# A change to a kernel

A Trainium2 kernel in raw Bass. Each change is traced through the code before it is run; then its result is given, and at the end why.

## The inputs

From the reference program:

~~~python
kernel_name = 'mk_gnn_preln_d2_gnn_r32_c0e4cc'
~~~

The reference program's inputs, by name, type and shape:

~~~text
x: float32 [3125, 256]
src: int32 [53125]
dst: int32 [53125]
edge_type_16: int32 [53125]
L0_gnn_U: float32 [4, 256, 16]
L0_gnn_Dmat: float32 [256, 256]
L0_gnn_head_w: float32 [4]
L1_gnn_relvectors: float32 [16, 256]
L1_gnn_w_ih: float32 [768, 256]
L1_gnn_w_hh: float32 [768, 256]
L1_gnn_b_ih: float32 [768]
L1_gnn_b_hh: float32 [768]
~~~

## The kernel

This version passes the check below. Parts that the changes do not touch are left out, as marked.

~~~python
import concourse.bass as bass
from concourse import mybir
from contextlib import ExitStack
FRONT = 192
PAD_NODE = 1 << 20
WINDOW = 125
TILES = 18
BIG = 1.0e30
HALO_EDGES = 128
FEW = 5
def gnn_kernel(nc, x, edges, U, Dmat, head_w, rel, w_ih, w_hh, b_ih, b_hh, out):
    fp32, int32, bf16 = mybir.dt.float32, mybir.dt.int32, mybir.dt.bfloat16
    ALU, ACT = mybir.AluOpType, mybir.ActivationFunctionType
    AXX = mybir.AxisListType.X
    N, D = x.shape
    K, _, R = U.shape
    KR = K * R
    RELS = rel.shape[0]
    G3 = w_ih.shape[0]
    W, C = WINDOW, TILES
    NW = N // W
    SPAN = C * 128
    EP = edges.shape[1]
    E = EP - FRONT - SPAN - 256
    EF = E // W
    CH = D // 128
    HALO = 3 * HALO_EDGES + 2
    BLOCKS = -(-E // SPAN)
# ... lines 29 to 32 left out
    B, BW = N // FEW, W // FEW
# ... lines 34 to 36 left out
    assert N == NW * W and NW % 4 == 1 and BLOCKS <= NW and E == EF * W and C == CHUNKS[-1][1]
    ctx = ExitStack()
    with ctx:
        def sb(name, shape, dt=fp32):
            return ctx.enter_context(nc.sbuf_tensor(name, shape, dt))
# ... lines 42 to 47 stand in the diff
        xs = sb("xs", [W, NW, D])
        zus = sb("zus", [W, NW, KR])
        wide = sb("wide", [128, NW * D])
        PACK = KR + 3 * (RELS + 1)
        cnt_rows = sb("cnt_rows", [PACK, N])
        cnt3 = cnt_rows[:, :].bitcast(bf16)[:, 0:N]
# ... lines 54 to 56 left out
        ident = sb("ident", [128, 128])
# ... lines 58 to 64 left out
        wihT = sb("wihT", [128, CH, G3])
        whhT = sb("whhT", [128, CH, G3])
        relw = sb("relw", [PACK, 4 * D])
        relw3 = relw[:, :].bitcast(bf16)[:, 0:4 * D]
# ... lines 69 to 72 left out
        def part(p, at, n, dt=fp32):
            v = SH[0:p, at:at + n]
            return v if dt == fp32 else v.bitcast(dt)
# ... lines 76 to 100 left out
        Ds, DD, Us, hn, hTs, junk, junk2 = carve(setup, (128, 128, 128, W, 128, W, W),
                                                  ((CH, D), (CH, D), (CH, KR), (2, D), (2, CH * W), EF, EF))
# ... lines 103 to 107 left out
        prod, V, cut = carve(layer, (128, 128, K * C), (C * KR, (C, SUMS), (2, HALO)))
        cntT, h2T, redT, rz, nn, dd, outs, redS = carve(layer, (KR + RELS + 1, 128, 128, W, W, W, W, W),
# ... lines 110 to 116 stand in the diff
        bad = sb("bad", [1, 5])
        general = sb("general", [1, 1], int32)
# ... lines 119 to 130 left out
        low_col = sb("low_col", [128, B], bf16)
        key_col = sb("key_col", [128, B], bf16)
        iota_b = sb("iota_b", [128, W], bf16)
# ... lines 134 to 168 left out
        lows = [narrow(oh[:, 1, :]), narrow(oh[:, 0, :])]
        keys = [narrow(part(128, SPAN, SPAN)), narrow(part(128, 0, SPAN))]
        many = [narrow(zus[:, :, :].rearrange("p t n -> p (t n)")), narrow(part(W, 2 * SPAN, SPAN))]
# ... lines 172 to 187 left out
        stat = sb("stat", [W, 6])
        mvw = sb("mvw", [W, 2])
# ... lines 190 to 195 stand in the diff
        l_dst = sem("l_dst")
        l_x = [sem(f"l_x{i}") for i in range(5)]
# ... lines 198 to 202 left out
        l_h2 = [sem(f"l_h2{h}") for h in range(2)]
        st_zu = sem("st_zu")
        st_h2 = sem("st_h2")
        st_out = sem("st_out")
# ... lines 207 to 212 stand in the diff
        p_relw = sem("p_relw")
        g_zs = [[sem(f"g_zs{h}{c}") for c in range(3)] for h in range(2)]
# ... lines 215 to 273 left out
        lows_made = sem("lows_made")
        keys_made = sem("keys_made")
        many_made = sem("many_made")
        many_kept = sem("many_kept")
        sum_made = sem("sum_made")
        sum_kept = sem("sum_kept")
        sum_turned = sem("sum_turned")
# ... lines 281 to 289 left out
        cnt_kept = sem("cnt_kept")
# ... lines 291 to 298 left out
        V_made = sem("V_made")
# ... lines 300 to 311 left out
        h2_made = sem("h2_made")
        red_made = sem("red_made")
        red_kept = sem("red_kept")
        h2T_made = sem("h2T_made")
        h2T_kept = sem("h2T_kept")
        cntT_kept = sem("cntT_kept")
        gates_made = sem("gates_made")
        rz_made = sem("rz_made")
        nn_pre = sem("nn_pre")
        nn_made = sem("nn_made")
# ... lines 322 to 343 left out
        any_agg_made = many_made
        any_agg_kept = many_kept
        any_red_made = sum_made
        any_red_kept = sum_kept
# ... lines 348 to 353 stand in the diff
        GROUPS_OF_FIVES = -(-BW // 4)
        def fives(g):
            return 4 * g, min(4 * g + 4, BW)
# ... lines 357 to 368 left out
        def load_rows(eng, a, b, loaded):
            with eng.Fori(a, b) as t:
                first = eng.value_load(starts[0:1, bass.ds(t, 1)], min_val=0, max_val=E)
                rows = edges[0, bass.ds(first + FRONT, SPAN)]
                eng.dma_start(rows_i[:, bass.ds(t * 128, 128)],
                              bass.AP(edges.tensor, rows.offset, [[EP, 3], [128, C], [1, 128]])).then_inc(loaded, 16)
# ... lines 375 to 386 left out
        def _(sp):
            for off, to, loaded in ((0, dcur, l_dst), (1, dnext, l_next), (HALO_EDGES + 1, dfar, l_next)):
                sp.dma_start(to, edges[1, FRONT + off:FRONT + off + E].rearrange("(p f) -> p f", p=W)).then_inc(loaded, 16)
# ... lines 390 to 398 left out
            def load_window(t, h):
                first = sp.value_load(starts[0:1, bass.ds(t, 1)], min_val=0, max_val=E)
                one = edges[1, bass.ds(first + FRONT, SPAN)]
                sp.dma_start(dst_bc[h], bass.AP(edges.tensor, one.offset, [[0, W], [1, SPAN]])).then_inc(l_bc[h], 16)
# ... lines 403 to 405 left out
            for i in range(5):
                a, b = i * NW // 5, (i + 1) * NW // 5
                sp.wait_ge(v_zu, b + CREDIT)
# ... lines 409 to 415 left out
            def store_h2(t, h):
                sp.wait_ge(h2_made, t + 1)
                sp.dma_start(h2_table[bass.ds(t * W, W), :], h2s[:, h, :]).then_inc(st_h2, 16)
                sp.wait_ge(st_h2, 16 * (t + 1))
                sp.sem_inc(h2s_free, 1)
            def prefetch(t, h):
                sp.wait_ge(oht_made, t + 1)
                sp.wait_ge(cut_raw, t + 1)
                load_window(t + 2, h)
# ... lines 425 to 431 stand in the diff
                    sp.dma_start(relw3[KR + m * RELS:KR + (m + 1) * RELS, :], low3[:, m, :]).then_inc(l_bias, 16)
                    sp.dma_start(relw3[KR + 3 * RELS + m:KR + 3 * RELS + m + 1, :], bias3[:, m, :]).then_inc(l_bias, 16)
            def load_h2(t, h):
                sp.dma_start(h2s[:, h, :], h2_table[bass.ds(t * W, W), :]).then_inc(l_h2[h], 16)
            def out_window(t, h):
                sp.wait_ge(out_made, t + 1)
                sp.dma_start(out[bass.ds(t * W, W), :], outs[:, h, :]).then_inc(st_out, 16)
                sp.wait_ge(st_out, 16 * (t + 1))
                sp.sem_inc(outs_free, 1)
            def turn(t, h):
                out_window(t, h)
                load_h2(t + 2, h)
            def place_relations():
                sp.wait_ge(v_bias, 3)
                sp.wait_ge(a_relw, 2)
                sp.dma_start(relw[KR:KR + RELS, :], relw_low[:, :]).then_inc(l_bias, 16)
                sp.dma_start(relw[KR + RELS:KR + RELS + 1, :], bfull[:, :]).then_inc(l_bias, 16)
            def second_layer():
                load_h2(0, 0)
                load_h2(1, 1)
                for t in range(NW - 2):
                    turn(t, t % 2)
                out_window(NW - 2, 1)
                out_window(NW - 1, 0)
                sp.wait_ge(st_out, 16 * NW)
            def windowed():
                load_window(0, 0)
                load_window(1, 1)
# ... lines 460 to 470 stand in the diff
                for n, to in enumerate((src_col[:, 0:BLOCKS, :], any_dst_i, any_kind_i)):
                    sp.dma_start(to, edges[n, FRONT:FRONT + BLOCKS * SPAN].rearrange(
                        "(q p j) -> p q j", p=128, j=C)).then_inc(any_in, 16)
                with sp.Fori(0, BLOCKS) as q:
                    sp.wait_ge(any_L_made, q + 1 + FREE)
                    sp.dma_start(logit_table[:, bass.ds(q * SPAN, SPAN)].rearrange("k (p j) -> p k j", j=C),
                                 any_L[:, bass.ds(q * K * C, K * C)].rearrange("p (k j) -> p k j", k=K)).then_inc(any_L_out, 16)
                sp.wait_ge(any_L_out, 16 * BLOCKS)
                with sp.Fori(0, BLOCKS) as q:
                    sp.wait_ge(any_row_used, q * K + FREE)
                    one = edges[1, bass.ds(q * SPAN + FRONT, SPAN)]
                    sp.dma_start(any_dst_row, bass.AP(edges.tensor, one.offset, [[0, W], [1, SPAN]])).then_inc(l_any_dst, 16)
                    for k in range(K):
# ... lines 484 to 486 left out
                        sp.dma_start(any_row, bass.AP(logit_table.tensor, one.offset, [[0, W], [1, SPAN]])).then_inc(l_any_row, 16)
# ... lines 488 to 498 left out
        def _(pool):
            nc.gpsimd.iota(win_first[:, :], pattern=[[W, NW]], base=0, channel_multiplier=0,
                           allow_small_or_imprecise_dtypes=True).then_inc(c_first, 1)
            nc.gpsimd.memset(ident[:, :], 0.0).then_inc(c_pool, 1)
# ... lines 503 to 520 left out
            def source_rows(t, i, h):
                if t % GRP == 0:
                    pool.wait_ge(a_col, 3 * (t // GRP) + 1)
                if t >= 2:
                    pool.wait_ge(V_made, t - 1 + CREDIT)
# ... lines 526 to 534 left out
            def block_gather(q, n, index, table, to):
                nc.gpsimd.tensor_copy(sidx[:, n % 2, :], index[:, bass.ds(q * C, C)]).then_inc(any_idx, 1)
                def rows():
# ... lines 538 to 595 left out
        def _(dve):
# ... lines 597 to 679 left out
            def turn_h(t, h):
                dve.wait_ge(p_hT, t + 1 + CREDIT)
# ... lines 682 to 698 left out
            nc.vector.scalar_tensor_tensor(bad[:, 2:3], bad[:, 1:2], float(SPAN), bad[:, 0:1], ALU.is_gt, ALU.add).then_inc(v_chk, 1)
# ... lines 700 to 702 left out
            nc.vector.tensor_tensor(bad[:, 4:5], bad[:, 2:3], bad[:, 3:4], ALU.add).then_inc(v_chk, 1)
# ... lines 704 to 708 left out
            nc.vector.tensor_scalar(hst[:, 1:2], hst[:, 0:1], -1.0, None, ALU.mult).then_inc(v_head, 1)
# ... lines 710 to 715 left out
            nc.vector.tensor_scalar(VV[:, :, :], VV[:, :, :], 0.25, None, ALU.mult).then_inc(v_gd, 1)
            dve.wait_ge(v_gd, 4)
            dve.wait_ge(c_ident, 1)
            for c in range(CH):
                d = VV[:, c, c * 128:(c + 1) * 128]
                nc.vector.scalar_tensor_tensor(d, ident[:, :], 0.5, d, ALU.mult, ALU.add).then_inc(v_gd, 1)
# ... lines 722 to 731 left out
            nc.vector.tensor_tensor(hst[:, 5:6], hst[:, 4:5], hst[:, 2:3], ALU.mult).then_inc(v_head, 1)
            dve.wait_ge(v_head, 5)
            dve.wait_ge(p_gd, 4)
            nc.vector.tensor_scalar(UV[:, :], ps(4, KR, 0, D), hst[:, 5:6], None, ALU.mult).then_inc(v_head, 1)
            def one_hots(t, h):
                in0 = iota_w[:, 0:W].unsqueeze(1).broadcast_to([128, C, W])
                if t:
                    dve.wait_ge(targets_made, t)
                    col = ps(3, 128, 3 * 128, 3 * 128 + C)
                else:
                    col = dst_col[:, 0, :]
                col = col.unsqueeze(2).broadcast_to([128, C, W])
                o = oh[:, h, :].rearrange("p (j w) -> p j w", j=C)
                nc.vector.scalar_tensor_tensor(o, in0, win_first[:, bass.ds(t, 1)], col, ALU.add,
# ... lines 746 to 762 stand in the diff
                    dve.wait_ge(last_third, t)
                nc.vector.tensor_tensor(rem[:, :], h2s[:, h, :], thirds(t)[:, 0, :], ALU.subtract).then_inc(rem_made, 1)
# ... lines 765 to 782 left out
            def relation_one_hots(t):
                kc = flat(kind_col[:, :, :], t, C).unsqueeze(2).broadcast_to([128, C, RELS])
                io = iota_w[:, 0:RELS].unsqueeze(1).broadcast_to([128, C, RELS])
                nc.vector.tensor_tensor(V[:, :, KR + K:SUMS], io, kc, ALU.is_equal).then_inc(ohk_made, 1)
            def logits(t, i, h, c):
# ... lines 788 to 790 left out
                nc.vector.tensor_tensor(prod[:, a * KR:b * KR], zs[h][:, a * KR:b * KR], ps(c, 128, 0, (b - a) * KR),
                                        ALU.mult).then_inc(prod_made, 1)
                dve.wait_ge(prod_made, 3 * t + c + 1)
                nc.vector.tensor_reduce(L[:, 1 + a:1 + b, :],
                                        prod[:, a * KR:b * KR].rearrange("p (j k r) -> p j k r", k=K, r=R),
                                        AXX, ALU.add).then_inc(L_made, 1)
            def biases():
                dve.wait_ge(l_gru, 16 * 5)
                nc.vector.tensor_tensor(bfull[:, 0:2 * D], brow[:, 0, 0:2 * D], brow[:, 1, 0:2 * D], ALU.add).then_inc(v_bias, 1)
# ... lines 800 to 808 left out
            def scan(t, h):
                dve.wait_ge(LT_made, t + 1)
                dve.wait_ge(cut_made, t + 1)
                nc.vector.tensor_tensor_scan(runs[:, 0, :], cutf[:, h, 1:2 * HALO_EDGES + 1], ps(3, K * C, 0, 256), -BIG,
                                             ALU.add, ALU.max).then_inc(runs_made, 1)
                nc.vector.tensor_tensor_scan(runs[:, 1, ::-1], cutf[:, h, HALO_EDGES + 2:HALO][:, ::-1],
                                             ps(3, K * C, 128, 384)[:, ::-1],
                                             -BIG, ALU.add, ALU.max).then_inc(runs_made, 1)
# ... lines 817 to 825 left out
            def weigh_rows(t, h):
                dve.wait_ge(P_made, t + 1)
                nc.vector.tensor_tensor(V[:, :, 0:KR].rearrange("p j (k r) -> p j k r", k=K),
# ... lines 829 to 831 left out
                                        ALU.mult).then_inc(V_made, 1)
# ... lines 833 to 869 left out
            def weigh(t, sums):
                nc.vector.tensor_scalar(den[:, 0, :], sums[:, KR:KR + K], 1e-16, None, ALU.add).then_inc(den_made, 1)
# ... lines 872 to 874 left out
                nc.vector.tensor_tensor(means[:, 0:KR].rearrange("p (k r) -> p k r", k=K),
                                        sums[:, 0:KR].rearrange("p (k r) -> p k r", k=K),
                                        den[:, 1, :].unsqueeze(2).broadcast_to([W, K, R]), ALU.mult).then_inc(means_made, 1)
                nc.vector.tensor_copy(means[:, KR:KR + 3 * RELS].rearrange("p (m r) -> p m r", m=3),
                                      sums[:, KR + K:SUMS].unsqueeze(1).broadcast_to([W, 3, RELS])).then_inc(means_made, 1)
            def keep_means(t):
                dve.wait_ge(turned_made, t + 1)
                dve.wait_ge(cnt_kept, t + 1)
                nc.vector.tensor_copy(meansT[:, :], ps(4, PACK, 0, W)).then_inc(meansT_made, 1)
            def renew(t):
# ... lines 885 to 888 left out
                nc.vector.tensor_tensor(xt, xt, tmp[:, :], ALU.add).then_inc(x1_made, 1)
# ... lines 890 to 894 left out
                nc.vector.bn_aggr(mvw[:, :], stat[:, :]).then_inc(var_made, 1)
            def shift(t):
# ... lines 897 to 915 stand in the diff
                nc.vector.tensor_tensor(dd[:, :], dd[:, :], rz[:, h, D:2 * D], ALU.mult).then_inc(mix, 1)
                dve.wait_ge(mix, 3 * t + 2)
                nc.vector.tensor_tensor(dd[:, :], dd[:, :], nn[:, :], ALU.add).then_inc(mix, 1)
                dve.wait_ge(mix, 3 * t + 3)
                dve.wait_ge(outs_free, t + 1)
                nc.vector.tensor_tensor(outs[:, h, :], dd[:, :], flat(xs[:, :, :], t, D), ALU.add).then_inc(out_made, 1)
            def windowed():
# ... lines 923 to 930 left out
                overlapped(attend)
                shift(NW - 1)
# ... lines 933 to 938 stand in the diff
                col = flat(dst_col[:, :, :], q, C).unsqueeze(2).broadcast_to([128, C, W])
                nc.vector.scalar_tensor_tensor(oh[:, 0, :].rearrange("p (j w) -> p j w", j=C), in0,
                                               win_first[:, bass.ds(t, 1)], col, ALU.add, ALU.is_equal).then_inc(any_oh, 1)
            def by_blocks():
# ... lines 943 to 949 left out
                nc.vector.tensor_scalar(any_near, dst_col[:, 0:BLOCKS, :].rearrange("p q j -> p (q j)"), float(N - 1),
# ... lines 951 to 956 left out
                with dve.Fori(0, BLOCKS) as q:
                    dve.wait_ge(any_g, 16 * 2 * C * (q + 1))
                    nc.vector.tensor_tensor(prod[:, :], zs[0], zs[1], ALU.mult).then_inc(any_prod, 1)
                    dve.wait_ge(any_prod, q + 1)
                    nc.vector.tensor_reduce(any_L[:, bass.ds(q * K * C, K * C)].rearrange("p (k j) -> p j k", k=K),
                                            prod[:, :].rearrange("p (j k r) -> p j k r", k=K, r=R),
                                            AXX, ALU.add).then_inc(any_L_made, 1)
                dve.wait_ge(any_zero, 2)
                with dve.Fori(0, BLOCKS) as q:
                    dve.wait_ge(l_any_dst, 16 * (q + 1))
                    for k in range(K):
                        dve.wait_ge(l_any_row, 16 * (q * K + k + 1))
                        dve.nop(nofuse=True)
                        with dve.Fori(0, NW) as t:
                            n = (q * K + k) * NW + t
                            nc.vector.tensor_scalar(any_mask, any_dst_row, node_id[0:W, bass.ds(t, 1)], BIG,
                                                    ALU.is_equal, ALU.mult).then_inc(any_masks, 1)
                            dve.wait_ge(any_masks, 2 * n + 1)
                            nc.vector.scalar_tensor_tensor(any_masked, any_mask, BIG, any_row, ALU.subtract,
                                                           ALU.add).then_inc(any_masks, 1)
# ... lines 977 to 984 left out
                with dve.Fori(0, BLOCKS) as q:
# ... lines 986 to 993 left out
                    nc.vector.tensor_tensor(V[:, :, 0:KR].rearrange("p j (k r) -> p j k r", k=K),
                                            zs[0].rearrange("p (j k r) -> p j k r", k=K, r=R),
                                            V[:, :, KR:KR + K].unsqueeze(3).broadcast_to([128, C, K, R]),
                                            ALU.mult).then_inc(any_V, 1)
                    kc = flat(kind_col[:, :, :], q, C).unsqueeze(2).broadcast_to([128, C, RELS])
                    io = iota_w[:, 0:RELS].unsqueeze(1).broadcast_to([128, C, RELS])
                    nc.vector.tensor_tensor(V[:, :, KR + K:SUMS], io, kc, ALU.is_equal).then_inc(any_ohk, 1)
# ... lines 1001 to 1041 left out
        def _(act):
# ... lines 1043 to 1053 left out
            nc.scalar.activation(unfit[:, :, :], unfit[:, :, :], ACT.Relu, accum_out=misfits[:, :]).then_inc(a_misfit, 1)
# ... lines 1055 to 1070 left out
            def keep_columns(g):
# ... lines 1072 to 1074 left out
                for n, to in enumerate((src_col, dst_col, kind_col)):
                    nc.scalar.activation(to[:, a:b, :], v[:, :, n, :], ACT.Copy).then_inc(a_col, 1)
            a, b = GROUPS[0]
            act.wait_ge(l_rows[0], 16 * b)
            nc.scalar.activation(rows_f[:, 0:b * 128], rows_i[:, 0:b * 128], ACT.Copy).then_inc(a_rowf, 1)
# ... lines 1080 to 1083 left out
            def keep_keys():
                act.wait_ge(p_keys, 1)
                for to, b, at in ((key_col, 0, 0), (low_col, 1, W)):
                    nc.scalar.activation(to[:, 0:4 * W], ps(b, 128, 0, 4 * W), ACT.Copy).then_inc(a_keys, 1)
                    nc.scalar.activation(to[:, 4 * W:5 * W], ps(2, 128, at, at + W), ACT.Copy).then_inc(a_keys, 1)
# ... lines 1089 to 1091 left out
            def keep_weights(groups=range(8)):
                for g in groups:
                    n, c, half = g // 4, g // 2 % 2, g % 2
                    act.wait_ge(p_wT, g + 1)
                    to = (wihT, whhT)[n]
                    nc.scalar.activation(to[:, c, half * G3 // 2:(half + 1) * G3 // 2], ps((7, 3)[g % 2], 128, 0, G3 // 2),
                                         ACT.Copy).then_inc(a_wT, 1)
            def keep_relations():
                act.wait_ge(p_relT, 1)
                nc.scalar.activation(relT[:, :], ps(5, 128, 0, CH * RELS), ACT.Copy).then_inc(a_relT, 1)
                act.wait_ge(p_relw, 1)
                nc.scalar.activation(relw_low[:, 0:2 * D], ps(7, RELS, 0, 2 * D), ACT.Copy).then_inc(a_relw, 1)
                nc.scalar.activation(relw_low[:, 2 * D:3 * D], ps(4, RELS, 0, D), ACT.Copy).then_inc(a_relw, 1)
            act.sem_inc(h2s_free, CREDIT)
            act.sem_inc(cnt_kept, 1)
            def cuts(t, h):
                act.wait_ge(cut_raw, t + 1)
                nc.scalar.activation(cutf[:, h, 1:HALO], cut[:, h, 1:HALO], ACT.Copy, scale=-BIG).then_inc(cut_made, 1)
            def attend(t, i, h, first, last):
# ... lines 1111 to 1114 left out
                if not last:
                    targets(t + 1)
# ... lines 1117 to 1128 stand in the diff
                        keep_many(0, g)
# ... lines 1130 to 1135 stand in the diff
                    act.wait_ge(zd_made[2], t)
                away = dst_bc[h].bitcast(fp32)
# ... lines 1138 to 1140 left out
            def targets(t):
                nc.scalar.activation(ps(3, 128, 3 * 128, 3 * 128 + C), dst_col[:, t, :], ACT.Copy).then_inc(targets_made, 1)
# ... lines 1143 to 1148 left out
            def keep_turned(t):
                act.wait_ge(hrow_turned, t + 1)
                nc.scalar.activation(hTw, ps(5, 128, 0, CH * W), ACT.Copy).then_inc(hTw_kept, 1)
            def pack_counts(t):
                act.wait_ge(meansT_made, t + 1)
                nc.scalar.activation(cnt3[KR:, t * W:(t + 1) * W], meansT[KR:, :], ACT.Copy).then_inc(cnt_kept, 1)
            def keep_counts(t):
                act.wait_ge(meansT_made, t + 1)
                act.nop(nofuse=True)
                nc.scalar.activation(cnt_rows[KR:KR + RELS, bass.ds(t * W, W)], meansT[KR:KR + RELS, :],
                                     ACT.Copy).then_inc(cnt_kept, 1)
            def first_of_rows(t):
                if t == 0:
                    act.wait_ge(l_bias, 96)
                nc.scalar.activation(thirds(t)[:, 0, :], flat(xs[:, :, :], t, D), ACT.Relu, bias=rsw[:, 2:3],
                                     scale=rsw[:, 1:2]).then_inc(first_third, 1)
            def second_of_rows(t):
                act.wait_ge(rem_made, t + 1)
                nc.scalar.activation(thirds(t)[:, 1, :], rem[:, :], ACT.Copy).then_inc(second_third, 1)
            def keep_many(t, g):
                a, b = fives(g)
                if t == 0 and g == 0:
                    act.wait_ge(zu3_made, 5 * NW)
                elif t == 1 and g == 0:
                    act.wait_ge(zd_made[2], NW)
                elif g == 0:
# ... lines 1175 to 1181 stand in the diff
                nc.scalar.activation(rsw[:, 0:1], mvw[:, 1:2], ACT.Ln, bias=eps_col[0:W, :]).then_inc(ln_made, 1)
                act.wait_ge(ln_made, 2 * t + 1)
                nc.scalar.activation(rsw[:, 1:2], rsw[:, 0:1], ACT.Exp, scale=-0.5).then_inc(ln_made, 1)
                act.wait_ge(h2s_free, t + 1)
                act.wait_ge(rsw_made, t + 1)
                act.nop(nofuse=True)
# ... lines 1188 to 1200 stand in the diff
                keep_rows(t)
            def keep_rows(t):
                act.wait_ge(h2T_made, t + 1)
                nc.scalar.activation(h2T[:, :], ps(6, 128, 0, CH * W), ACT.Copy).then_inc(h2T_kept, 1)
            def update(t, h, sums):
                keep_own(t, h)
                act.wait_ge(red_made, t + 1)
                act.nop(nofuse=True)
                for c in range(CH):
                    nc.scalar.activation(redT[:, c * W:(c + 1) * W], sums[c], ACT.Copy).then_inc(red_kept, 1)
                gates(t, h)
            def gates(t, h):
                act.wait_ge(gates_made, t + 1)
                nc.scalar.activation(rz[:, h, :], ps((4, 2)[h], W, 0, 2 * D), ACT.Sigmoid).then_inc(rz_made, 1)
                act.wait_ge(nn_pre, 2 * t + 2)
                nc.scalar.activation(nn[:, :], nn[:, :], ACT.Tanh).then_inc(nn_made, 1)
            def windowed():
# ... lines 1218 to 1220 left out
                keep_weights()
                keep_relations()
# ... lines 1223 to 1231 stand in the diff
                keep_relations()
                with act.Fori(0, BLOCKS) as q:
# ... lines 1234 to 1248 left out
                act.wait_ge(cnt_kept, NW + 1)
# ... lines 1250 to 1253 left out
        def _(pe):
            pe.sem_inc(p_hT, CREDIT)
            mm, tr = nc.tensor.matmul, nc.tensor.transpose
            pe.wait_ge(c_few, 3)
            pe.wait_ge(v_diag, 2)
            mm(ps(6, W, 0, W), all_ones, last_diag, start=True, stop=True).then_inc(p_last, 1)
# ... lines 1260 to 1262 left out
            mm(ps(7, 1, 0, NW), ones[0:W, :], cnt[:, :], start=True, stop=True).then_inc(p_tot, 1)
            pe.wait_ge(a_misfit, 1)
            mm(ps(5, 1, 0, 1), ones[0:W, :], misfits[:, :], start=True, stop=True).then_inc(p_flag, 1)
            pe.wait_ge(v_over, 1)
            mm(ps(6, 1, 0, FIVES), ones[0:W, :], over[:, :], start=True, stop=True).then_inc(p_over, 1)
# ... lines 1268 to 1303 left out
            pe.wait_ge(v_zu, NW + CREDIT)
# ... lines 1305 to 1325 left out
            def turn_weights(groups=range(8)):
                pe.wait_ge(l_gru, 16 * 5)
                for g in groups:
# ... lines 1329 to 1331 left out
                    for m in range(WC // 2):
                        last = tr(ps((7, 3)[g % 2], 128, m * 128, (m + 1) * 128),
                                  wrow[:, n * WC + half * WC // 2 + m, c * 128:(c + 1) * 128], ident[:, :])
                    last.then_inc(p_wT, 1)
            def relation_products():
                for c in range(CH):
                    last = tr(ps(5, 128, c * RELS, (c + 1) * RELS), rels[:, c * 128:(c + 1) * 128], ident[0:RELS, 0:RELS])
# ... lines 1339 to 1341 left out
                for b, lo, hi in ((7, 0, 2 * D), (4, 2 * D, 3 * D)):
                    for c in range(CH):
                        last = mm(ps(b, RELS, 0, hi - lo), relT[:, c * RELS:(c + 1) * RELS], wihT[:, c, lo:hi],
                                  start=c == 0, stop=c == CH - 1)
                last.then_inc(p_relw, 1)
                pe.wait_ge(a_relw, 2)
            def target_rows(t):
# ... lines 1349 to 1354 stand in the diff
                                      zu3[:, m, :], start=m == 0, stop=m == 2)
                    last.then_inc(zd_made[c], 1)
            def turn_logits(t):
                pe.wait_ge(L_made, 3 * t + 3)
                for s in range(3):
                    last = tr(ps(3, K * C, s * 128, (s + 1) * 128), L[:, s:s + C, :].rearrange("p j k -> p (j k)"), ident[:, :])
                last.then_inc(LT_made, 1)
            def turn_most(t):
                pe.wait_ge(segmax_made, t + 1)
                tr(ps(4, 128, 0, K * C), segmax[:, :], ident[0:K * C, 0:K * C]).then_inc(mT_made, 1)
            def attend(t, h, ahead):
# ... lines 1366 to 1368 left out
                if ahead:
# ... lines 1370 to 1372 left out
                pe.wait_ge(P_kept, t + 1)
                pe.wait_ge(V_made, t + 1 + CREDIT)
# ... lines 1375 to 1380 stand in the diff
                    for g in range(GROUPS_OF_FIVES):
                        count_pairs(0, g)
                turn_means(t)
                if ahead:
                    turn_most(t + 1)
# ... lines 1386 to 1391 stand in the diff
                    last = tr(ps(5, 128, c * W, (c + 1) * W), hrow[:, c * 128:(c + 1) * 128], ident[0:W, 0:W])
                last.then_inc(hrow_turned, 1)
            def dense_part(t):
                pe.wait_ge(hTw_kept, t + 1)
                for c in range(CH):
                    mm(ps(6, W, 0, D), hTw[:, c * W:(c + 1) * W], VV[:, c, :], start=c == 0, stop=False)
# ... lines 1398 to 1400 left out
            def turn_means(t):
                pe.wait_ge(means_made, 2 * t + 2)
                tr(ps(4, PACK, 0, W), means[:, :], ident[0:W, 0:W]).then_inc(turned_made, 1)
            def add_means(t):
                pe.wait_ge(meansT_made, t + 1)
                mm(ps(6, W, 0, D), meansT[0:KR, :], UV[:, :], start=False, stop=True).then_inc(grad_made, 1)
# ... lines 1407 to 1447 stand in the diff
                    last = tr(ps(6, 128, c * W, (c + 1) * W), h2s[:, h, c * 128:(c + 1) * 128], ident[0:W, 0:W])
                last.then_inc(h2T_made, 1)
# ... lines 1450 to 1459 stand in the diff
                mm(ps(rzb, W, 0, 2 * D), cntT[KR:, h, :], relw[KR:KR + RELS + 1, 0:2 * D], start=True, stop=False)
                mm(ps(nb, W, 0, 2 * D), cntT[KR:, h, :], relw[KR:KR + RELS + 1, 2 * D:4 * D], start=True, stop=False)
            def row_gates(t, h):
                rzb, nb = ((4, 5), (2, 3))[h]
                pe.wait_ge(h2T_kept, t + 1)
                for c in range(CH):
                    mm(ps(rzb, W, 0, 2 * D), h2T[:, c * W:(c + 1) * W], whhT[:, c, 0:2 * D], start=False, stop=False)
                    mm(ps(nb, W, D, 2 * D), h2T[:, c * W:(c + 1) * W], whhT[:, c, 2 * D:3 * D], start=False, stop=False)
            def gates(t, h):
                rzb, nb = ((4, 5), (2, 3))[h]
                pe.wait_ge(red_kept, 2 * t + 2)
                for c in range(CH):
                    mm(ps(rzb, W, 0, 2 * D), redT[:, c * W:(c + 1) * W], wihT[:, c, 0:2 * D], start=False, stop=c == CH - 1)
                    last = mm(ps(nb, W, 0, D), redT[:, c * W:(c + 1) * W], wihT[:, c, 2 * D:3 * D], start=False, stop=c == CH - 1)
                last.then_inc(gates_made, 1)
            def windowed():
# ... lines 1476 to 1480 left out
                turn_row(0)
                turn_logits(0)
# ... lines 1483 to 1490 stand in the diff
                own_gates(t, h)
                pe.sem_inc(red_made, 1)
                gates(t, h)
            def by_blocks():
# ... lines 1495 to 1528 left out
                pe.wait_ge(l_bias, 32)
                windows(pe, block_gru)
            way(pe, windowed, by_blocks)
def kernel(**inputs):
# ... lines 1533 to 1540 left out
    rows = []
    for name, before, after in (("src", 0, 0), ("dst", -1, PAD_NODE), ("edge_type_16", 0, 0)):
# ... lines 1543 to 1553 left out
~~~

## The check

Each version is built for the chip and then run in the instruction-level simulator with its race detector on. The run must end, and the outputs must be finite and agree with the reference within bounds. A version can fail by a data race, a semaphore race, a deadlock, NaN or inf, wrong values, a read of memory that it has not written, or a refusal by the build. The simulator fills memory that was never written with NaN and refuses most reads of bytes that still belong to an earlier tile.

## Change 1, to the kernel above

~~~diff
--- before.py
+++ after.py
@@ -42,6 +42,7 @@
         def sem(name):
             return ctx.enter_context(nc.semaphore(name))
         zu_table = nc.dram_tensor("zu_table", [N, KR], fp32, kind="Internal").ap()
+        own_table = nc.dram_tensor("own_table", [N, 3 * D], fp32, kind="Internal").ap()
         h2_table = nc.dram_tensor("h2_table", [N, D], fp32, kind="Internal").ap()
         logit_table = nc.dram_tensor("logit_table", [K, BLOCKS * SPAN], fp32, kind="Internal").ap()
         most_table = nc.dram_tensor("most_table", [N, K], fp32, kind="Internal").ap()
@@ -110,7 +111,7 @@
                                                         ((2, W), CH * W, CH * W, (2, 2 * D), D, D, (2, D), D))
         cnt = sb("cnt", [W, NW])
         misfits = sb("misfits", [W, 1])
-        unfit = sb("unfit", [W, 2, EF])
+        unfit = part(W, 2 * NW * 128 + 1536, 2 * EF).rearrange("p (a b) -> p a b", a=2)
         half_below = sb("half_below", [W, NW])
         tot = sb("tot", [1, NW + 2])
         tdiff = sb("tdiff", [1, NW])
@@ -190,6 +191,9 @@
         rsw = sb("rsw", [W, 3])
         tmp = sb("tmp", [W, D])
         h2s = sb("h2s", [W, 2, D])
+        h2T_own = sb("h2T_own", [128, CH * W])
+        own_out = sb("own_out", [W, 3 * D])
+        own_in = part(W, 3 * SPAN, 2 * 3 * D).rearrange("p (h d) -> p h d", h=2)
         banks = [ctx.enter_context(nc.psum_tensor(f"bank{i}", [128, 512], fp32)) for i in range(8)]
         def ps(i, p, a, b):
             return banks[i][0:p, a:b]
@@ -207,6 +211,14 @@
         h2s_free = sem("h2s_free")
         outs_free = sem("outs_free")
         l_bias = sem("l_bias")
+        own_turned = sem("own_turned")
+        own_rows = sem("own_rows")
+        own_made = sem("own_made")
+        own_kept = sem("own_kept")
+        st_own = sem("st_own")
+        l_own = [sem(f"l_own{h}") for h in range(2)]
+        rz_sum = sem("rz_sum")
+        rel_made = sem("rel_made")
         a_relw = sem("a_relw")
         a_relT = sem("a_relT")
         p_relT = sem("p_relT")
@@ -348,6 +360,7 @@
         CREDIT = 2
         FREE = 1
         SPLIT = 6
+        LEAD = 9
         GRP = 512 // (3 * C)
         GROUPS = [(a, min(a + GRP, NW)) for a in range(0, NW, GRP)]
         WC = G3 // 128
@@ -425,7 +438,12 @@
                 if t == 0:
                     place_parts()
                 else:
+                    if t >= 2:
+                        store_own(t - 2)
                     store_h2(t - 1, 1 - h)
+            def store_own(t):
+                sp.wait_ge(own_kept, 2 * t + 2)
+                sp.dma_start(own_table[t * W:(t + 1) * W, :], own_out[:, :]).then_inc(st_own, 16)
             def place_parts():
                 sp.wait_ge(v_parts, 10)
                 for m in range(3):
@@ -460,11 +478,30 @@
                 load_gru()
                 for t in range(NW - 2):
                     prefetch(t, t % 2)
+                store_own(NW - 4)
                 store_h2(NW - 3, 0)
+                store_own(NW - 3)
                 store_h2(NW - 2, 1)
+                store_own(NW - 2)
                 store_h2(NW - 1, 0)
                 sp.wait_ge(rem_made, NW)
-                second_layer()
+                sp.wait_ge(own_turned, NW)
+                sp.wait_ge(V_made, NW + CREDIT)
+                load_own(0, 0)
+                load_own(1, 1)
+                load_h2(0, 0)
+                load_h2(1, 1)
+                store_own(NW - 1)
+                sp.wait_ge(st_own, 16 * NW)
+                for t in range(NW):
+                    out_window(t, t % 2)
+                    if t + 2 < NW:
+                        load_own(t + 2, t % 2)
+                        load_h2(t + 2, t % 2)
+                sp.wait_ge(st_out, 16 * NW)
+            def load_own(t, h):
+                sp.wait_ge(st_own, 16 * min(t + 2, NW))
+                sp.dma_start(own_in[:, h, :], own_table[t * W:(t + 1) * W, :]).then_inc(l_own[h], 16)
             def by_blocks():
                 load_gru()
                 place_relations()
@@ -746,17 +783,19 @@
                                                ALU.is_equal).then_inc(oh_made, 1)
             def pair_one_hots(t):
                 h = t % 2
-                io = iota_b[:, :].unsqueeze(1).broadcast_to([128, BW, W])
                 if t == 0:
                     dve.wait_ge(agg_made, NW - 1)
                 elif t == 1:
                     dve.wait_ge(agg_made, NW)
                 else:
                     dve.wait_ge(many_made, GROUPS_OF_FIVES * (t - 1))
-                for col, to, made in ((low_col, lows[h], lows_made), (key_col, keys[h], keys_made)):
-                    nc.vector.tensor_tensor(to.rearrange("p (g w) -> p g w", g=BW), io,
-                                            col[:, t * BW:(t + 1) * BW].unsqueeze(2).broadcast_to([128, BW, W]),
-                                            ALU.is_equal).then_inc(made, 1)
+                pair_part(low_col, lows[h], lows_made, t, 0, BW)
+                pair_part(key_col, keys[h], keys_made, t, 0, BW)
+            def pair_part(col, to, made, t, a, b):
+                io = iota_b[:, :].unsqueeze(1).broadcast_to([128, b - a, W])
+                nc.vector.tensor_tensor(to.rearrange("p (g w) -> p g w", g=BW)[:, a:b, :], io,
+                                        col[:, t * BW + a:t * BW + b].unsqueeze(2).broadcast_to([128, b - a, W]),
+                                        ALU.is_equal).then_inc(made, b - a)
             def remainder(t, h):
                 dve.wait_ge(first_third, t + 1)
                 if t:
@@ -897,19 +936,37 @@
                 dve.wait_ge(ln_made, 2 * t + 2)
                 nc.vector.scalar_tensor_tensor(rsw[:, 2:3], mvw[:, 0:1], -1.0, rsw[:, 1:2], ALU.mult, ALU.mult).then_inc(rsw_made, 1)
             def gru(t, i, h):
+                bank = (5, 7)[h]
                 dve.wait_ge(sum_made, t + 1)
-                nc.vector.tensor_copy(redS[:, :], ps(0, W, D, 2 * D)).then_inc(sum_kept, 1)
+                if t:
+                    dve.wait_ge(sum_turned, t)
+                nc.vector.tensor_copy(redS[:, :], ps(bank, W, D, 2 * D)).then_inc(sum_kept, 1)
                 dve.wait_ge(sum_kept, 2 * t + 1)
-                nc.vector.tensor_tensor(redS[:, :], redS[:, :], ps(0, W, 0, D), ALU.add).then_inc(sum_kept, 1)
-                if t + 2 < NW:
-                    pair_one_hots(t + 2)
-                mix_gates(t, h)
+                nc.vector.tensor_tensor(redS[:, :], redS[:, :], ps(bank, W, 0, D), ALU.add).then_inc(sum_kept, 1)
+                ahead = t + 3 < NW
+                if ahead:
+                    dve.wait_ge(many_made, GROUPS_OF_FIVES * (t + 2))
+                    pair_part(low_col, lows[1 - h], lows_made, t + 3, 0, BW)
+                    pair_part(key_col, keys[1 - h], keys_made, t + 3, 0, BW // 2)
+                dve.wait_ge(gates_made, t + 1)
+                dve.wait_ge(l_own[h], 16 * (i + 1))
+                nc.vector.tensor_tensor(rz[:, h, :], ps((4, 2)[h], W, 0, 2 * D), own_in[:, h, 0:2 * D], ALU.add).then_inc(rz_sum, 1)
+                if ahead:
+                    pair_part(key_col, keys[1 - h], keys_made, t + 3, BW // 2, BW)
+                dve.wait_ge(rz_made, t + 1)
+                nc.vector.tensor_tensor(nn[:, :], rz[:, h, 0:D], own_in[:, h, 2 * D:3 * D], ALU.mult).then_inc(nn_pre, 1)
+                dve.wait_ge(nn_pre, 2 * t + 1)
+                nc.vector.tensor_tensor(nn[:, :], nn[:, :], ps((3, 6)[h], W, D, 2 * D), ALU.add).then_inc(nn_pre, 1)
+                dve.wait_ge(l_h2[h], 16 * (i + 1))
+                update(t, h)
             def mix_gates(t, h):
                 gate = (5, 3)[h]
                 dve.wait_ge(rz_made, t + 1)
                 nc.vector.tensor_tensor(nn[:, :], rz[:, h, 0:D], ps(gate, W, D, 2 * D), ALU.mult).then_inc(nn_pre, 1)
                 dve.wait_ge(nn_pre, 2 * t + 1)
                 nc.vector.tensor_tensor(nn[:, :], nn[:, :], ps(gate, W, 0, D), ALU.add).then_inc(nn_pre, 1)
+                update(t, h)
+            def update(t, h):
                 dve.wait_ge(nn_made, t + 1)
                 nc.vector.tensor_tensor(dd[:, :], h2s[:, h, :], nn[:, :], ALU.subtract).then_inc(mix, 1)
                 dve.wait_ge(mix, 3 * t + 1)
@@ -933,6 +990,7 @@
                 remainder(NW - 1, 0)
                 rest_of_rows(NW - 1)
                 pair_one_hots(1)
+                pair_one_hots(2)
                 each_window(gru)
             def block_one_hots(q, t):
                 in0 = iota_w[:, 0:W].unsqueeze(1).broadcast_to([128, C, W])
@@ -1117,12 +1175,15 @@
                 if not last:
                     dense_row(t + 1)
                     cuts(t + 1, 1 - h)
+                if t >= 2:
+                    keep_own_gates(t - 2)
                 if not first:
                     normalise_rows(t - 1, 1 - h)
                     first_of_rows(t - 1)
                 if t + 2 < NW:
                     target_one_hots(t + 2, i + 1, h)
                 if not first:
+                    own_transposed(t - 1)
                     second_of_rows(t - 1)
                 if last:
                     for g in range(GROUPS_OF_FIVES):
@@ -1130,6 +1191,15 @@
                 pack_counts(t)
                 if not last:
                     keep_turned(t + 1)
+            def own_transposed(t):
+                act.wait_ge(own_turned, t + 1)
+                nc.scalar.activation(h2T_own[:, :], ps(7, 128, 0, CH * W), ACT.Copy).then_inc(own_rows, 1)
+            def keep_own_gates(t):
+                act.wait_ge(own_made, t + 1)
+                if t:
+                    act.wait_ge(st_own, 16 * t)
+                nc.scalar.activation(own_out[:, 2 * D:3 * D], ps(2, W, 0, D), ACT.Copy).then_inc(own_kept, 1)
+                nc.scalar.activation(own_out[:, 0:2 * D], ps(7, W, 0, 2 * D), ACT.Copy).then_inc(own_kept, 1)
             def target_one_hots(t, i, h):
                 act.wait_ge(l_bc[h], 16 * (i + 1))
                 if t:
@@ -1175,7 +1245,7 @@
                     act.wait_ge(sum_made, t - 1)
                 act.wait_ge(many_made, GROUPS_OF_FIVES * t + g + 1)
                 nc.scalar.activation(many[t % 2].rearrange("p (a g d) -> p g a d", a=NW, g=BW)[:, a:b, :, :],
-                                     ps((7, 1)[g % 2], W, 0, (b - a) * W).rearrange("p (g a d) -> p g a d", g=b - a, a=NW),
+                                     ps(g % 2, W, 0, (b - a) * W).rearrange("p (g a d) -> p g a d", g=b - a, a=NW),
                                      ACT.Copy).then_inc(many_kept, 1)
             def normalise_rows(t, h):
                 act.wait_ge(var_made, t + 1)
@@ -1188,13 +1258,20 @@
                 nc.scalar.activation(h2s[:, h, :], flat(xs[:, :, :], t, D), ACT.Relu, bias=rsw[:, 2:3],
                                      scale=rsw[:, 1:2]).then_inc(h2_made, 1)
             def gru(t, i, h):
-                if t + 1 < NW:
-                    for g in range(GROUPS_OF_FIVES):
-                        keep_many(t + 1, g)
-                keep_rows(t)
                 act.wait_ge(sum_turned, t + 1)
-                nc.scalar.activation(redT[:, :], ps(6, 128, CH * W, 2 * CH * W), ACT.Copy).then_inc(red_kept, CH)
-                gates(t, h)
+                if t:
+                    act.wait_ge(gates_made, t)
+                nc.scalar.activation(redT[:, :], ps((3, 6)[h], 128, 0, CH * W), ACT.Copy).then_inc(red_kept, CH)
+                act.wait_ge(rz_sum, t + 1)
+                nc.scalar.activation(rz[:, h, :], rz[:, h, :], ACT.Sigmoid).then_inc(rz_made, 1)
+                if t + 2 < NW:
+                    for g in range(3):
+                        keep_many(t + 2, g)
+                act.wait_ge(nn_pre, 2 * t + 2)
+                nc.scalar.activation(nn[:, :], nn[:, :], ACT.Tanh).then_inc(nn_made, 1)
+                if t + 2 < NW:
+                    for g in range(3, GROUPS_OF_FIVES):
+                        keep_many(t + 2, g)
             def keep_own(t, h):
                 nc.scalar.activation(cntT[KR:, h, :], cnt_rows[KR:KR + RELS + 1, bass.ds(t * W, W)],
                                      ACT.Copy).then_inc(cntT_kept, 1)
@@ -1223,9 +1300,14 @@
                 target_one_hots(1, 0, 1)
                 keep_turned(0)
                 overlapped(attend)
+                keep_own_gates(NW - 2)
                 normalise_rows(NW - 1, 0)
                 first_of_rows(NW - 1)
                 second_of_rows(NW - 1)
+                own_transposed(NW - 1)
+                keep_own_gates(NW - 1)
+                for g in range(GROUPS_OF_FIVES):
+                    keep_many(1, g)
                 each_window(gru)
             def by_blocks():
                 keep_weights()
@@ -1349,6 +1431,8 @@
                 pe.wait_ge(oht_made, t + 1)
                 pe.wait_ge(zu3_made, 5 * t + 5)
                 for c, (a, b) in enumerate(CHUNKS):
+                    if c == 2 and t >= 3:
+                        pe.wait_ge(own_kept, 2 * (t - 3) + 1)
                     for j in range(a, b):
                         for m in range(3):
                             last = mm(ps(c, 128, (j - a) * KR, (j - a + 1) * KR), ohT[:, j * 128:(j + 1) * 128],
@@ -1375,6 +1459,8 @@
                 for j in range(C):
                     last = mm(ps(5, W, 0, SUMS), oh[:, h, j * W:(j + 1) * W], V[:, j, :], start=j == 0, stop=j == C - 1)
                 last.then_inc(agg_made, 1)
+                if t:
+                    turn_own(t - 1)
                 if ahead:
                     turn_logits(t + 1)
                 else:
@@ -1386,6 +1472,27 @@
                 add_means(t)
                 if ahead:
                     turn_row(t + 1)
+                if t:
+                    own_products(t - 1)
+            def turn_own(t):
+                pe.wait_ge(h2_made, t + 1)
+                for c in range(CH):
+                    last = tr(ps(7, 128, c * W, (c + 1) * W), h2s[:, t % 2, c * 128:(c + 1) * 128], ident[0:W, 0:W])
+                last.then_inc(own_turned, 1)
+            def own_products(t):
+                pe.wait_ge(own_rows, t + 1)
+                pe.wait_ge(own_kept, 2 * t)
+                pe.wait_ge(cnt_kept, t + 2)
+                if t == 0:
+                    pe.wait_ge(l_bias, 96)
+                packed = cnt3[KR:, t * W:(t + 1) * W]
+                mm(ps(7, W, 0, 2 * D), packed, relw3[KR:, 0:2 * D], start=True, stop=False)
+                mm(ps(2, W, 0, D), packed, relw3[KR:, 3 * D:4 * D], start=True, stop=False)
+                for c in range(CH):
+                    rows = h2T_own[:, c * W:(c + 1) * W]
+                    mm(ps(7, W, 0, 2 * D), rows, whhT[:, c, 0:2 * D], start=False, stop=c == CH - 1)
+                    last = mm(ps(2, W, 0, D), rows, whhT[:, c, 2 * D:3 * D], start=False, stop=c == CH - 1)
+                last.then_inc(own_made, 1)
             def turn_row(t):
                 pe.wait_ge(hrow_made, t + 1)
                 for c in range(CH):
@@ -1407,41 +1514,57 @@
             def count_pairs(t, g):
                 a, b = fives(g)
                 if g == 0:
-                    pe.wait_ge(lows_made, t + 1)
-                    pe.wait_ge(keys_made, t + 1)
+                    pe.wait_ge(lows_made, BW * (t + 1))
+                    pe.wait_ge(keys_made, BW * (t + 1))
                 n = GROUPS_OF_FIVES * t + g
                 if n >= 2:
                     pe.wait_ge(many_kept, n - 1)
                 for k in range(a, b):
-                    last = mm(ps((7, 1)[g % 2], W, (k - a) * W, (k - a + 1) * W), lows[t % 2][:, k * W:(k + 1) * W],
+                    last = mm(ps(g % 2, W, (k - a) * W, (k - a + 1) * W), lows[t % 2][:, k * W:(k + 1) * W],
                               keys[t % 2][:, k * W:(k + 1) * W], start=True, stop=True)
                 last.then_inc(many_made, 1)
-            def gru(t, i, h):
-                pe.wait_ge(many_kept, GROUPS_OF_FIVES * (t + 1))
-                if t:
-                    pe.wait_ge(sum_kept, 2 * t)
-                for a in range(NW):
+            def sum_blocks(t, lo, hi):
+                bank = (5, 7)[t % 2]
+                for a in range(lo, hi):
+                    if a == 0:
+                        pe.wait_ge(many_kept, GROUPS_OF_FIVES * (t + 1))
+                        if t >= 2:
+                            pe.wait_ge(sum_kept, 2 * t - 2)
+                        if t == 1:
+                            pe.wait_ge(own_kept, 2 * NW)
                     if t == 0:
                         pe.wait_ge(last_third, a + 1)
                     v = thirds(a)
-                    own = many[t % 2][:, a * W:(a + 1) * W]
+                    rows = many[t % 2][:, a * W:(a + 1) * W]
                     if a:
-                        mm(ps(0, W, 0, D), own, v[:, 2, :], start=False, stop=False)
-                    last = mm(ps(0, W, 0, 2 * D), own, v[:, 0:2, :].rearrange("p m d -> p (m d)"), start=a == 0, stop=a == NW - 1)
+                        mm(ps(bank, W, 0, D), rows, v[:, 2, :], start=False, stop=False)
+                    last = mm(ps(bank, W, 0, 2 * D), rows, v[:, 0:2, :].rearrange("p m d -> p (m d)"), start=a == 0, stop=a == NW - 1)
                     if not a:
-                        mm(ps(0, W, 0, D), own, v[:, 2, :], start=False, stop=False)
-                    if t + 1 < NW and a % 4 == 3 or a == NW - 1 and t + 1 < NW:
-                        count_pairs(t + 1, a // 4)
-                last.then_inc(sum_made, 1)
-                turn_rows(t, i, h)
-                packed_gates(t, h)
+                        mm(ps(bank, W, 0, D), rows, v[:, 2, :], start=False, stop=False)
+                    if t + 1 < NW and a >= LEAD and (a - LEAD) % 2 == 0 and (a - LEAD) // 2 < GROUPS_OF_FIVES:
+                        count_pairs(t + 1, (a - LEAD) // 2)
+                    if a == NW - 1:
+                        last.then_inc(sum_made, 1)
+            def gru(t, i, h):
+                more = t + 1 < NW
+                sum_blocks(t, LEAD if t else NW - 1, NW)
+                if more:
+                    sum_blocks(t + 1, 0, 5)
                 pe.wait_ge(sum_kept, 2 * t + 2)
-                pe.wait_ge(h2T_kept, t + 1)
+                if t >= 2:
+                    pe.wait_ge(nn_pre, 2 * t - 2)
                 for c in range(CH):
-                    last = tr(ps(6, 128, (CH + c) * W, (CH + c + 1) * W), redS[:, c * 128:(c + 1) * 128], ident[0:W, 0:W])
+                    last = tr(ps((3, 6)[h], 128, c * W, (c + 1) * W), redS[:, c * 128:(c + 1) * 128], ident[0:W, 0:W])
                 last.then_inc(sum_turned, 1)
-                row_gates(t, h)
-                gates(t, h)
+                if more:
+                    sum_blocks(t + 1, 5, LEAD)
+                pe.wait_ge(red_kept, 2 * t + 2)
+                mm(ps((3, 6)[h], W, D, 2 * D), cnt3[KR:, t * W:(t + 1) * W], relw3[KR:, 2 * D:3 * D], start=True, stop=False)
+                for c in range(CH):
+                    rows = redT[:, c * W:(c + 1) * W]
+                    mm(ps((4, 2)[h], W, 0, 2 * D), rows, wihT[:, c, 0:2 * D], start=c == 0, stop=c == CH - 1)
+                    last = mm(ps((3, 6)[h], W, D, 2 * D), rows, wihT[:, c, 2 * D:3 * D], start=False, stop=c == CH - 1)
+                last.then_inc(gates_made, 1)
             def turn_rows(t, i, h):
                 pe.wait_ge(l_h2[h], 16 * (i + 1))
                 for c in range(CH):
@@ -1450,10 +1573,6 @@
             def own_gates(t, h):
                 relation_gates(t, h)
                 row_gates(t, h)
-            def packed_gates(t, h):
-                rzb, nb = ((4, 5), (2, 3))[h]
-                for b, lo in ((rzb, 0), (nb, 2 * D)):
-                    mm(ps(b, W, 0, 2 * D), cnt3[KR:, t * W:(t + 1) * W], relw3[KR:, lo:lo + 2 * D], start=True, stop=False)
             def relation_gates(t, h):
                 rzb, nb = ((4, 5), (2, 3))[h]
                 pe.wait_ge(cntT_kept, t + 1)
@@ -1483,8 +1602,10 @@
                 turn_most(0)
                 for t in range(NW):
                     attend(t, t % 2, t < NW - 1)
-                pe.wait_ge(cnt_kept, NW + 1)
-                pe.wait_ge(l_bias, 96)
+                sum_blocks(0, 0, LEAD)
+                turn_own(NW - 1)
+                own_products(NW - 1)
+                sum_blocks(0, LEAD, NW - 1)
                 each_window(gru)
             def block_gru(t, i, h):
                 turn_rows(t, i, h)
~~~

### Trace

1. The hunks in order.
- DRAM `own_table` is added. `unfit` moves from its own tensor into `SH` at word 2\*NW\*128+1536.
- `h2T_own` and `own_out` are new; `own_in` is a view of `SH` at 3\*SPAN. Nine semaphores and LEAD=9 are new.
- SP: `store_own` and `load_own`, with a new second-layer sequence.
- DVE: `pair_part` increments by b-a; `gru` is rebuilt with sum banks (5,7) and pairs three windows ahead; `update` is split out; `pair_one_hots(2)` is added.
- ACT: `own_transposed`, `keep_own_gates`, counts in banks 0/1, `keep_many` two windows ahead.
- PE: `turn_own` and `own_products` in banks 7 and 2, `sum_blocks`, reordered `gru`; `packed_gates` is removed.

2. Sizes. `keep_many` splits W=125 into a=NW and d=5, so NW=25 and BW=25; 2\*D fits a bank with CH=2, so D=256. GROUPS_OF_FIVES=7. LEAD=9 gives a=9,11,...,21 for g=0..6, all seven groups, and SPAN=2304.

3. Space. New tensors take 250\*4 + 768\*4 = 4072 bytes per partition; the old `unfit` gives back 8\*EF. The total cannot be formed. Neither can the semaphore total, to which nine are added. The lines that set the extent of `SH` and the start of each `carve` are left out, so aliasing of `unfit` and `own_in` is judged only by the waits shown.

4. Does `own_in` land on live layer data? SP waits `V_made` NW+CREDIT, by which point DVE has used `zs`. It also waits `own_turned` 25. `turn_own(24)` follows the last aggregation matmuls on PE, whose matmuls complete in program order, so reads of V are finished. Whether `rz` or `redT` shares those words is not shown.

5. Bank 7 in attention. `own_products(t-2)` ends PE attend(t-1), then `turn_own(t-1)` overwrites bank 7 in attend(t) with no wait on `own_kept`. Is the ACT read over? ACT attend(t) runs `keep_own_gates(t-2)` before `normalise_rows(t-1)`, whose `h2_made` reaches t. `turn_own` has `pe.wait_ge(h2_made, t + 1)` with argument t-1, thus t. The Trainium skill (PSUM page) calls ScalarE's queue strict FIFO, and Ln and Exp with their own waits stand between the copies and the h2 write. The read precedes the write. `own_products` then waits `own_rows` before overwriting the transposes.

6. Bank 2. `own_products(t-1)` follows `turn_logits(t+1)`, which waits `L_made` 3(t+1)+3, so DVE has read zd chunk 2. The next `target_rows(t+2)` waits `own_kept` 2(t-1)+1, the count after the bank 2 copy of t-1, which `keep_own_gates` issues first. For argument 3 that is 1; for 24, 43. Both are reachable.

7. Weights and counts: `own_products(t)` waits `cnt_kept` t+2; ACT's initial sem_inc gives 1, so pack t is done. `l_bias` 96 is six copies of 16. `whhT` was copied before `a_relw` 2, which PE awaited. `cnt3[KR:]` and `relw3[KR:]` start at the same partition.

8. `own_out` and SP. `keep_own_gates(t)` waits `st_own` 16t. `store_own(t-1)` stands in `prefetch(t+1)` and waits `own_kept` 2t, which ACT attend(t+1) supplies; ACT needs it in attend(t+2). The last prefetch is 22, storing 20; 21, 22, 23 follow, and 24 comes after the loads. Only one store is in flight. `load_own(0)` waits 32, `load_own(22)` min(24,25)\*16=384. `load_own(t+2)` follows `out_made` t+1, after rz_sum and nn have read slot h. `load_h2(0,0)` follows `st_h2`, `rem_made` 25 and `own_turned` 25, covering the readers of both slots.

9. Does PE attend deadlock? `turn_own(t-1)` needs ACT normalise(t-1), which needs DVE `var_made` t. If DVE scanned t+1 before renewing t-1 there would be a cycle, but the order inside DVE attend is left out. Existing ACT order, with normalise(t-1) before `pack_counts(t)`, fits an early renew.

10. Pair buffers. `pair_one_hots` 0, 1, 2 give counts 25, 50, 75; keys come as 12+13. `pair_one_hots(2)` writes slot 0 after `many_made` 7, so `count_pairs(0)` has finished. gru(t) waits `many_made` 7(t+2), so count(t+1), sharing parity with t+3, is over. t=21 makes 24, the last.

11. Count banks. n=6 uses bank 0 (g=6) and n=7 also bank 0 (g=0), while its wait is only `many_kept` 6. Is that a collision? `sum_blocks` at a==0 has `pe.wait_ge(many_kept, GROUPS_OF_FIVES * (t + 1))`, giving 7 before a=9. The suspicion fails, and each later window repeats it. First use of banks 0 and 1 follows `L_made` 75 through `turn_logits(24)`.

12. `many`. ACT writes window t+2 over slot t after the omitted branch's wait `sum_made` T-1=t+1. `keep_many(1)` waits `zd_made[2]` 25.

13. Sum banks. sum(0) in bank 5 begins after `turn_means(24)` had `means_made` 50. sum(1) in bank 7 waits `own_kept` 50. sum(2) in bank 5 waits `sum_kept` 2, and sum(24) waits 46. For t=0, blocks 0-8, 9-23, then 24 are issued with only one start=True, at a=0. Intervening own products touch banks 7 and 2 and clear no bit of bank 5.

14. Gate banks. The transposes go to bank 3 or 6 after `nn_pre` 2t-2, when window t-2 has been read. `red_kept` 2t+2 precedes the start=True matmul at columns D:2D, so clearing the bank's bits harms nothing. rz in 4 or 2 is overwritten at t after `nn_pre` of t-2, which implies rz_sum of t-2. `redT` waits `gates_made` t; `redS` waits `sum_turned` t. The hidden n term (3D:4D) comes from `own_in`, the input term (2D:3D) from the bank, so the sum is right.

15. Circular waits in gru. At t=0: PE finishes sum 0; before its block 0 of sum 1 it needs `many_kept` 14, supplied by ACT's loop before gru. DVE's rz_sum(0) needs `many_made` 14, issued at a=9..21. At t=5: DVE needs count(6), issued in PE gru(5), drained by ACT gru(4) after rz_made(4); its Tanh(4) waits `nn_pre` of DVE gru(4) and stands behind `keep_many(6, 0..2)`, whose counts PE gru(5) issues without needing Tanh(4), so progress holds. At t=24 `more` and `ahead` are false and no count is awaited beyond 175.

16. Weighing. No fault is found in printed lines. The riskiest access is the bank 7 transpose over own gates, closed by `pe.wait_ge(h2_made, t + 1)` behind ACT's order. Residual risk lies in the unseen `SH` layout, the semaphore total and DVE's attend order. The forecast is a pass.

Verdict before the run: it passes the check (chance of passing: 77 in 100).

### Result

The version passed the check. It also gave the right result on a Trainium2 chip.

## Why change 1 passed

A near version deadlocked:

~~~text
DeadlockException: Deadlock detected!
simulate(): machine quiescent with 43 timeline(s) still parked — deadlock:
  core 0 I-11157: parked on SemWait { wait: SyncWait { sync_type: semaphore, id: 204, ant_name: Some("many_kept"), wait_mode: sem_ge_imm, wait_value: Some(8), wait_reg: None }, receive_overhead_ns: 29 }
  core 0 I-1118
~~~

From that version to this one:

~~~diff
--- before.py
+++ after.py
@@ -1301,12 +1301,12 @@
                 keep_turned(0)
                 overlapped(attend)
+                keep_own_gates(NW - 2)
                 normalise_rows(NW - 1, 0)
                 first_of_rows(NW - 1)
                 second_of_rows(NW - 1)
-                keep_own_gates(NW - 2)
                 own_transposed(NW - 1)
+                keep_own_gates(NW - 1)
                 for g in range(GROUPS_OF_FIVES):
                     keep_many(1, g)
-                keep_own_gates(NW - 1)
                 each_window(gru)
             def by_blocks():
@@ -1603,9 +1603,8 @@
                 for t in range(NW):
                     attend(t, t % 2, t < NW - 1)
-                sum_blocks(0, 0, 18)
+                sum_blocks(0, 0, LEAD)
                 turn_own(NW - 1)
-                sum_blocks(0, 18, 22)
                 own_products(NW - 1)
-                sum_blocks(0, 22, NW - 1)
+                sum_blocks(0, LEAD, NW - 1)
                 each_window(gru)
             def block_gru(t, i, h):
~~~

The easiest place to break is the handover from attention to the second layer. The PE first issues `sum_blocks(0, 0, LEAD)`. With LEAD=9 it stops at a=8, so the test `a >= LEAD` issues no `count_pairs(1, g)`. Next come `turn_own(NW - 1)` and `own_products(NW - 1)`. The scalar engine can therefore pass `own_turned` 25, then `own_made` 25, and reach `keep_many(1, 0)`, which drains the counts issued from a=9 on.

The near version ran `sum_blocks(0, 0, 18)` first. At a=13 it reaches g=2, n=7+2=9, and `pe.wait_ge(many_kept, n - 1)` asks for 8. This matches the message's `many_kept` value 8. Window 0 supplies only 7. The eighth comes from `keep_many(1, 0)`, which stood behind `own_transposed(NW - 1)` and its wait on `own_turned` 25, and `turn_own(NW - 1)` stood behind the parked PE. The message does not name the scalar wait, so that half is likely, derived from the code.

The other hunk moves `keep_own_gates(NW - 2)` ahead of `normalise_rows(NW - 1, 0)`, so `h2_made` 25 again implies that bank 7 has been read. That effect alone was not run. The rule is from the code: an in-order queue must not wait for a drain that stands behind its own later instruction.

The trace in hindsight. The forecast was right. Steps 5 and 11 decided most: bank 7 is protected by the `h2_made` order, and the window boundary by `many_kept` 7(t+1). Step 15 checked cycles in `gru` only. The handover, where the near version hung, was never traced: step 13 lists blocks "0-8, 9-23, then 24" only for the start flag. Step 12 is false in "the omitted branch's wait": `act.wait_ge(sum_made, t - 1)` is printed; its value t+1 for window t+2 is right. The other numbers recount correctly. Step 14 leaves out bank 2's first use at t=1, which `own_kept` 50 covers. Steps 3, 4 and 9 rested on left-out lines (space, the `SH` layout, the vector engine's attention order); the result settles them for this version.

To carry over. When matmul groups that wait for a drain are interleaved with a handover between phases, find the first group whose wait exceeds the drains already issued, and check that everything the draining engine needs from the PE before that drain, directly or through another engine, is issued earlier on the PE queue.
